# A change to a kernel

A Trainium2 kernel in raw Bass. Each change is traced through the code before it is run; then its result is given, and at the end why.

## The inputs

From the reference program:

~~~python
kernel_name = 'mk_decoder_preln_d2_seqx_r8_9af73f'
~~~

The reference program's inputs, by name, type and shape:

~~~text
x: float32 [64, 64, 128]
ctx_768: float32 [64, 64, 96]
L0_attn_W_in: float32 [512, 128]
L0_attn_conv_w: float32 [256, 1, 4]
L0_attn_conv_b: float32 [256]
L0_attn_W_x: float32 [40, 256]
L0_attn_W_dt: float32 [256, 8]
L0_attn_b_dt: float32 [256]
L0_attn_A_log: float32 [256, 16]
L0_attn_D: float32 [256]
L0_attn_W_out: float32 [128, 256]
L0_xattn_Wq: float32 [128, 128]
L0_xattn_bq: float32 [128]
L0_xattn_Wk: float32 [96, 128]
L0_xattn_bk: float32 [128]
L0_xattn_Wv: float32 [96, 128]
L0_xattn_bv: float32 [128]
L0_xattn_Wo: float32 [128, 128]
L0_xattn_bo: float32 [128]
L0_ffn_Wg: float32 [128, 8]
L0_ffn_W1: float32 [8, 128, 512]
L0_ffn_b1: float32 [8, 512]
L0_ffn_W2: float32 [8, 512, 128]
L0_ffn_b2: float32 [8, 128]
L1_attn_in_proj_weight: float32 [384, 128]
L1_attn_in_proj_bias: float32 [384]
L1_attn_out_proj_weight: float32 [128, 128]
L1_attn_out_proj_bias: float32 [128]
L1_xattn_Wq: float32 [128, 128]
L1_xattn_bq: float32 [128]
L1_xattn_Wk: float32 [96, 128]
L1_xattn_bk: float32 [128]
L1_xattn_Wv: float32 [96, 128]
L1_xattn_bv: float32 [128]
L1_xattn_Wo: float32 [128, 128]
L1_xattn_bo: float32 [128]
L1_ffn_router_w: float32 [8, 128]
L1_ffn_gate_w: float32 [8, 128, 256]
L1_ffn_gate_b: float32 [8, 256]
L1_ffn_up_w: float32 [8, 128, 256]
L1_ffn_up_b: float32 [8, 256]
L1_ffn_down_w: float32 [8, 256, 128]
L1_ffn_down_b: float32 [8, 128]
~~~

## The kernel

This version passes the check below. Parts that the changes do not touch are left out, as marked.

~~~python
import numpy as np
from contextlib import ExitStack
import concourse.bass as bass
from concourse import mybir
BATCH, SEQ, D, DC = 64, 64, 128, 96
TOKENS = BATCH * SEQ
P = 128
GROUP = 512
TILES = GROUP // P
GROUPS = TOKENS // GROUP
EXPERTS = 8
HEADS, HD = 16, 8
# ... lines 13 to 20 left out
    def __init__(self, sem, base=0):
        self.sem, self.base, self.n = sem, base, 0
# ... lines 23 to 34 left out
def bc(ap, axis, n):
    ap = ap.unsqueeze(axis)
    shape = list(ap.shape)
    shape[axis] = n
    return ap.broadcast_to(shape)
def rows(dram, g):
    return dram.rearrange("(n p) d -> p n d", p=P)[:, bass.ds(g * TILES, TILES), :]
class Memory:
# ... lines 43 to 45 left out
    def sb(self, name, shape, dt=F32):
        return self.ctx.enter_context(self.nc.sbuf_tensor(f"{self.prefix}_{name}", shape, dt))
    def ps(self, name, shape):
        return self.ctx.enter_context(self.nc.psum_tensor(f"{self.prefix}_{name}", shape, F32))
    def sem(self, name):
        self.sems.append(self.nc.alloc_semaphore(name=f"{self.prefix}_{name}"))
        return self.sems[-1]
# ... lines 53 to 72 left out
def layer_norm_moments(v, link, ln):
    v.tensor_tensor(ln.sum[:, :], ln.stats[:, :, 1], ln.stats[:, :, 4], ALU.add)
    v.tensor_tensor(ln.diff[:, :], ln.stats[:, :, 1], ln.stats[:, :, 4], ALU.subtract)
# ... lines 76 to 79 left out
def layer_norm_apply(v, x, ln, xn):
    for t in range(TILES):
        ins = v.tensor_scalar(xn[:, t, :], x[:, t, :], ln.mean[:, t:t + 1], ln.rstd[:, t:t + 1],
                              ALU.subtract, ALU.mult)
# ... lines 84 to 87 left out
def everything(t):
    return t[tuple(slice(None) for _ in t.shape)]
def sequence_rows(dram, half, g, n):
    return dram.rearrange("(s t u) d -> u s t d", u=2, t=BATCH // 2)[half, :, bass.ds(g * TILES, n * TILES), :]
def mamba_phase(nc, pre, w, src, x):
    N = 16
    RANK = 8
    TAPS = 4
    EXP_AND_LN = "natural_log_exp_and_others"
    PAD = TAPS - 1
    SEQS = GROUP // SEQ
    XD = 2 * N + RANK
    K = GROUPS * N
    CHUNKS = 4
    PER = N // CHUNKS
    DECAYS, DBXS, STATES, SCALED = 3, 4, 3, 3
    HALF = GROUP // 2
    with ExitStack() as ctx:
        m = Memory(nc, ctx, pre)
        ctx.callback(m.clear)
        ident = m.sb("ident", [P, P])
        w_in_t = m.sb("w_in_t", [D, 4, P])
        w_taps = m.sb("w_taps", [D, TAPS, 2, P])
        conv_b = m.sb("conv_b", [P, 2])
        w_x = m.sb("w_x", [P, 2, XD])
        w_dt = m.sb("w_dt", [RANK, 2, P])
        b_dt = m.sb("b_dt", [P, 2])
        a_neg = m.sb("a_neg", [P, 2, N])
        d_skip = m.sb("d_skip", [P, 2])
        w_out_t = m.sb("w_out_t", [P, 2, D])
# ... lines 118 to 121 left out
        xs = m.sb("xs", [P, 3, 2, GROUP])
# ... lines 123 to 125 left out
        e1 = m.sb("e1", [P, 2, GROUP])
        e1p = m.sb("e1p", [P, 2, GROUP])
        lnv = m.sb("lnv", [P, 2, GROUP])
        relu = m.sb("relu", [P, 2, GROUP])
        dt = m.sb("dt", [P, 2, 2, GROUP])
        u = m.sb("u", [P, 2, 2, GROUP])
        b_sb = m.sb("b_sb", [P, N, GROUP])
        dbx = m.sb("dbx", [P, DBXS, 2, GROUP])
# ... lines 134 to 139 left out
        rows_bc = nc.dram_tensor(f"{pre}_rows_bc", (2, 2 * N, GROUP), F32).ap()
        pA = m.ps("pA", [P, DECAYS, SEQS, SEQ])
        pT = m.ps("pT", [P, 2, 2, 2 * P])
        pY = m.ps("pY", [P, 2, HALF])
# ... lines 144 to 149 stand in the diff
        xd_psum, low_ready, c_psum, c_ready = m.sem("xd_psum"), m.sem("low_ready"), m.sem("c_psum"), m.sem("c_ready")
        bc_ready, bc_out = m.sem("bc_ready"), m.sem("bc_out")
        b_in = [m.sem(f"b_in{i}") for i in range(CHUNKS)]
        dt_psum, abs_ready, relu_ready = m.sem("dt_psum"), m.sem("abs_ready"), m.sem("relu_ready")
        soft_link, ln_ready = m.sem("soft_link"), m.sem("ln_ready")
        err_ready, fix_ready, dt_ready, u_ready = m.sem("err_ready"), m.sem("fix_ready"), m.sem("dt_ready"), m.sem("u_ready")
        da_ready, dbx_ready, scan_done = m.sem("da_ready"), m.sem("dbx_ready"), m.sem("scan_done")
        ta_psum, tb_psum, hc_ready, tb_used = m.sem("ta_psum"), m.sem("tb_psum"), m.sem("hc_ready"), m.sem("tb_used")
# ... lines 158 to 164 stand in the diff
            return slice((0, TILES, 2 * TILES)[part], (TILES, 2 * TILES, LANES)[part])
        def bank(name, g):
            first = {"xT": pM[:, 0, :], "x0": pM[:, 1, :], "x1": pT[:, 0, :, :].rearrange("p a b -> p (a b)"),
                     "xd": pT[:, 1, :, :].rearrange("p a b -> p (a b)"), "dt0": pM[:, 0, :], "dt1": pM[:, 1, :],
                     "c": pY[:, :, :].rearrange("p a b -> p (a b)"),
                     "z0": pT[:, 0, :, :].rearrange("p a b -> p (a b)"),
                     "z1": pT[:, 1, :, :].rearrange("p a b -> p (a b)")}
            side = {"xd": 0, "yB": 1, "dt0": 0, "dt1": 1, "c": 0, "z0": 1, "z1": 0, "xT": 1, "out": 0, "x0": 1, "x1": 0}
            if g == 0 and name in first:
                return first[name]
            if g == 1 and name == "xT":
                return pM[:, 0, :]
            return pM[:, side[name], :]
        @block.sync
        def _(sp):
            def load(g, n, sem):
                sp.dma_start(x[:, g * TILES:(g + n) * TILES, :],
# ... lines 182 to 193 stand in the diff
                sp.dma_start(rows_bc[g % 2], bc_sb[:, :]).then_inc(bc_out, 16)
                sp.wait_ge(bc_out, 16 * (g + 1))
            def load_b(g, i):
                reach(sp, dbx_ready, (g - 1) * N + (i + 1) * PER)
                sp.dma_start(b_sb[:, i * PER:(i + 1) * PER, :],
                             rows_bc[g % 2, i * PER:(i + 1) * PER, :].partition_broadcast(P)).then_inc(b_in[i], 16)
# ... lines 200 to 206 left out
        def _(pool):
# ... lines 208 to 216 left out
            def normalised(g):
                pool.wait_ge(rstd_ready, 3)
                pool.wait_ge(xT_psum, g)
                for t in range(TILES):
                    n = g * TILES + t
                    ins = pool.tensor_scalar(xn[:, t, :], xg(g)[:, t, :], ln.mean[:, n:n + 1], ln.rstd[:, n:n + 1],
                                             ALU.subtract, ALU.mult)
                ins.then_inc(xn_ready, 1)
            def soft_fix(g):
                pool.wait_ge(ln_ready, g + 1)
                pool.wait_ge(err_ready, g + 1)
                pool.tensor_tensor(lnv[:, :, :], lnv[:, :, :], e1[:, :, :], ALU.subtract).then_inc(fix_ready, 1)
            def make_u(g):
                pool.wait_ge(dt_ready, g + 1)
                pool.wait_ge(xs_ready, g + 1)
                pool.tensor_tensor(u[:, g % 2, :, :], dt[:, g % 2, :, :], xs[:, g % 3, :, :],
                                   ALU.mult).then_inc(u_ready, 1)
                pool.wait_ge(u_ready, g + 1)
# ... lines 235 to 238 left out
            def times_b(k):
                g, n = k // N, k % N
                if n % PER == 0:
                    pool.wait_ge(b_in[n // PER], 16 * (g + 1))
                reach(pool, scan_done, 2 * (k - DBXS + 1))
                if n == 12 and g + 1 < GROUPS:
                    pool.wait_ge(err_ready, g + 2)
                pool.tensor_tensor(dbx[:, k % DBXS, :, :], u[:, g % 2, :, :], bc(b_sb[:, n, :], 1, 2),
                                   ALU.mult).then_inc(dbx_ready, 1)
# ... lines 248 to 258 stand in the diff
                    gate(c - 1)
                if n == 13 and c + 1 < GROUPS:
                    soft_fix(c + 1)
                if n == 15 and c + 1 < GROUPS:
                    make_u(c + 1)
            gate(GROUPS - 1)
        @block.vector
        def _(v):
# ... lines 267 to 270 left out
            def layer_norm(part):
# ... lines 272 to 277 left out
                mean_a, mean_b = ln.stats[:, at, 1], ln.stats[:, at, 4]
                v.tensor_tensor(ln.sum[:, at], mean_a, mean_b, ALU.add)
                v.tensor_tensor(ln.diff[:, at], mean_a, mean_b, ALU.subtract)
                link(v.tensor_tensor(ln.m2[:, at], ln.stats[:, at, 2], ln.stats[:, at, 5], ALU.add))
                v.tensor_scalar(ln.mean[:, at], ln.sum[:, at], 0.5, None, ALU.mult)
# ... lines 283 to 288 stand in the diff
                for t in range(TILES):
                    n = g * TILES + t
                    ins = v.tensor_scalar(xn[:, t, :], x[:, n, :], ln.mean[:, n:n + 1], ln.rstd[:, n:n + 1],
                                          ALU.subtract, ALU.mult)
                ins.then_inc(xn_ready, 1)
                v.wait_ge(xn_ready, g + 1)
            def rounding_of_1p(g):
                v.wait_ge(soft_link, 2 * g + 2)
                v.scalar_tensor_tensor(e1[:, :, :], e1p[:, :, :], -1.0, e1[:, :, :], ALU.add,
                                       ALU.subtract).then_inc(err_ready, 1)
            def make_dt(g):
                reach(v, da_ready, 2 * (g - 1) * N)
                reach(v, u_ready, g - 1)
                v.wait_ge(fix_ready, g + 1)
                v.wait_ge(relu_ready, 2 * g + 2)
                v.tensor_tensor(dt[:, g % 2, :, :], lnv[:, :, :], relu[:, :, :], ALU.add).then_inc(dt_ready, 1)
            def scan(k, half):
                v.wait_ge(da_ready, 2 * k + half + 1)
                if half == 0:
                    v.wait_ge(dbx_ready, k + 1)
                    reach(v, ta_psum, k - STATES + 1)
                    reach(v, tb_psum, k - STATES + 1)
                v.tensor_tensor_scan(h[:, k % STATES, half, :],
                                     pA[:, (2 * k + half) % DECAYS, :, :].rearrange("p b t -> p (b t)"),
                                     dbx[:, k % DBXS, half, :], 0.0, ALU.mult, ALU.add).then_inc(scan_done, 1)
# ... lines 314 to 328 left out
            def skip_first(g):
                v.wait_ge(y_psum, (g + 1) * N)
                reach(v, o_psum, g)
                for half in range(2):
                    ins = v.scalar_tensor_tensor(y_sum[:, half, 0:HALF], xs[:, g % 3, half, 0:HALF],
                                                 d_skip[:, half:half + 1], pY[:, half, :], ALU.mult, ALU.add)
                ins.then_inc(ya_used, 1)
            def skip_last(g):
                v.wait_ge(yb_psum, g + 1)
                for half in range(2):
                    ins = v.scalar_tensor_tensor(y_sum[:, half, HALF:GROUP], xs[:, g % 3, half, HALF:GROUP],
                                                 d_skip[:, half:half + 1],
                                                 bank("yB", g)[:, half * HALF:(half + 1) * HALF], ALU.mult, ALU.add)
                ins.then_inc(y_used, 1)
            def residual(g):
                v.wait_ge(o_psum, g + 1)
                v.tensor_tensor(xg(g), bank("out", g).rearrange("p (t d) -> p t d", d=D), xg(g),
# ... lines 346 to 365 stand in the diff
                    skip_first(c - 1)
                if k < K:
                    scan(k, 0)
                    scan(k, 1)
# ... lines 370 to 375 left out
                if c + 1 < GROUPS:
                    if n == 8:
                        rounding_of_1p(c + 1)
                    if n == 12:
                        make_dt(c + 1)
            skip_first(GROUPS - 1)
            skip_last(GROUPS - 1)
            residual(GROUPS - 1)
# ... lines 384 to 392 stand in the diff
                reach(act, z_psum, 2 * g)
                reach(act, xs_psum, 2 * g)
                act.wait_ge(xT_psum, g + 1)
                act.activation(xnT[:, :, PAD:PAD + SEQ], bank("xT", g).rearrange("p (b t) -> p b t", t=SEQ),
# ... lines 397 to 404 left out
            def silu_x(g):
                reach(act, y_used, g - 2)
                reach(act, u_ready, g - 2)
                for half in range(2):
                    act.wait_ge(xs_psum, 2 * g + half + 1)
                    ins = act.activation(xs[:, g % 3, half, :], bank(f"x{half}", g), ACT.Silu,
                                         bias=conv_b[:, half:half + 1])
                ins.then_inc(xs_ready, 1)
            def copy_rows(g):
                act.wait_ge(xd_psum, g + 1)
                reach(act, dt_psum, 2 * g)
# ... lines 416 to 424 left out
                act.wait_ge(c_ready, g + 1)
            def soft_half(g, half):
                reach(act, fix_ready, g)
                reach(act, dt_ready, g)
# ... lines 429 to 439 stand in the diff
                act.wait_ge(soft_link, 2 * g + 2)
                act.activation(lnv[:, :, :], e1p[:, :, :], ACT.Ln).then_inc(ln_ready, 1)
            def decay(k, half):
                g, n = k // N, k % N
                reach(act, scan_done, 2 * k + half - DECAYS + 1)
                act.activation(pA[:, (2 * k + half) % DECAYS, :, 1:SEQ],
                               dt[:, g % 2, half, :].rearrange("p (b t) -> p b t", t=SEQ)[:, :, 1:SEQ],
                               ACT.Exp, scale=a_neg[:, half, n:n + 1]).then_inc(da_ready, 1)
            def scale_c(k, t):
                g, n = k // N, k % N
                if t == 0:
                    act.wait_ge(ta_psum, k + 1)
                    reach(act, y_psum, k - SCALED + 1)
# ... lines 453 to 458 stand in the diff
            soft_half(0, 0)
            soft_half(0, 1)
            soft_exp(0)
            logarithm(0)
            copy_c(0)
            copy_z(0, 0)
            copy_z(0, 1)
            for k in range(K + 2):
                c, n = k // N, k % N
# ... lines 468 to 473 stand in the diff
                if k < K:
                    decay(k, 1)
                if 0 <= k - 2 < K:
                    scale_c(k - 2, 1)
# ... lines 478 to 494 left out
                        logarithm(c + 1)
                    if n == 10:
                        copy_z(c + 1, 1)
                if n == 11 and c + 2 < GROUPS:
# ... lines 499 to 509 stand in the diff
                    ins = pe.transpose(bank("xT", g)[:, t * P:(t + 1) * P], xn[:, t, :], ident[:, :])
                ins.then_inc(xT_psum, 1)
            def project_z(g, half):
                if g == 0:
                    pe.wait_ge(xs_ready, 1)
                    pe.wait_ge(bc_ready, 1)
                elif half == 0:
                    pe.wait_ge(relu_ready, 2 * g + 2)
                else:
                    pe.wait_ge(c_ready, g + 1)
                pe.matmul(bank(f"z{half}", g).rearrange("p (b t) -> p b t", t=SEQ), w_in_t[:, 2 + half, :],
                          xnT[:, :, PAD:PAD + SEQ], start=True, stop=True).then_inc(z_psum, 1)
            def project_x(g, half, taps):
                for tap in taps:
                    if tap == 0:
# ... lines 525 to 530 stand in the diff
                    ins = pe.matmul(bank(f"x{half}", g).rearrange("p (b t) -> p b t", t=SEQ), w_taps[:, tap, half, :],
                                    xnT[:, :, tap:tap + SEQ], start=(tap == 0), stop=(tap == TAPS - 1))
                    if tap == TAPS - 1:
                        ins.then_inc(xs_psum, 1)
            def project_bcdt(g):
                pe.wait_ge(xs_ready, g + 1)
                for half in range(2):
                    ins = pe.matmul(bank("xd", g)[0:XD, :], w_x[:, half, :], xs[:, g % 3, half, :], start=(half == 0),
                                    stop=(half == 1))
                ins.then_inc(xd_psum, 1)
            def project_dt(g, half):
# ... lines 542 to 546 left out
                pe.matmul(bank(f"dt{half}", g), w_dt[:, half, :], dt_low[:, :], start=True, stop=True).then_inc(dt_psum, 1)
            def turn_c(g):
                pe.wait_ge(bc_ready, g + 1)
                if g >= 1:
                    pe.wait_ge(relu_ready, 2 * g + 1)
                for t in range(TILES):
                    ins = pe.matmul(bank("c", g)[:, t * N:(t + 1) * N], bc_sb[:, t * P:(t + 1) * P],
                                    ident[0:2 * N, N:2 * N], start=True, stop=True)
                ins.then_inc(c_psum, 1)
            def turn_last(k):
                pe.wait_ge(scan_done, 2 * k + 2)
                reach(pe, tb_used, k)
                for t in range(2):
                    for half in range(2):
                        ins = pe.transpose(pT[:, 1, t, half * P:(half + 1) * P],
                                           h[:, k % STATES, half, (2 + t) * P:(3 + t) * P], ident[:, :])
                ins.then_inc(tb_psum, 1)
            def turn_first(k):
# ... lines 565 to 568 left out
                for t in range(2):
                    for half in range(2):
                        ins = pe.transpose(pT[:, 0, t, half * P:(half + 1) * P],
                                           h[:, k % STATES, half, t * P:(t + 1) * P], ident[:, :])
                ins.then_inc(ta_psum, 1)
            def add_state(k):
# ... lines 575 to 582 left out
                for t in range(2):
                    for half in range(2):
                        ins = pe.matmul(pY[:, half, t * P:(t + 1) * P], hc[:, k % SCALED, t, half * P:(half + 1) * P],
                                        ident[:, :], start=False, stop=(n == N - 1 and t == 1 and half == 1))
                ins.then_inc(y_psum, 1)
            def turn_sum(g):
                pe.wait_ge(tb_used, (g + 1) * N)
                if g + 2 < GROUPS:
                    pe.wait_ge(xs_ready, g + 3)
# ... lines 592 to 595 left out
                for t in range(2):
                    for half in range(2):
                        ins = pe.transpose(bank("yB", g)[:, half * HALF + t * P:half * HALF + (t + 1) * P],
                                           acc[:, g % 2, t, half * P:(half + 1) * P], ident[:, :])
                ins.then_inc(yb_psum, 1)
            def project_out(g, tiles):
# ... lines 602 to 606 left out
                for t in tiles:
                    for half in range(2):
                        ins = pe.matmul(bank("out", g)[:, t * P:(t + 1) * P], y_sum[:, half, t * P:(t + 1) * P],
                                        w_out_t[:, half, :], start=(half == 0), stop=(half == 1))
# ... lines 611 to 618 stand in the diff
            project_z(0, 0)
            project_z(0, 1)
            turn_c(0)
            turn_x(1)
            project_x(1, 0, range(TAPS))
            project_x(1, 1, range(TAPS))
# ... lines 625 to 675 left out
def sparse_ffn_phase(nc, pre, w, src, dst, gated):
# ... lines 677 to 684 left out
    slots = nc.dram_tensor(f"{pre}_slots", (E * CAP + BLOCK, ROW), F32).ap()
    answers = nc.dram_tensor(f"{pre}_answers", (2 * TOKENS, D), F32).ap()
    with ExitStack() as ctx:
        m = Memory(nc, ctx, pre)
        ctx.callback(m.clear)
        ident = m.sb("ident", [P, P])
# ... lines 691 to 710 left out
        both = m.sb("both", [P, 2, TILES, E], BF16)
# ... lines 712 to 725 left out
        before = m.sb("before", [1, BLOCKS])
# ... lines 727 to 738 left out
        bank = m.ps("bank", [P, 8, GROUP])
# ... lines 740 to 742 left out
        consts, bf_ready, ids_done = m.sem("consts"), m.sem("bf_ready"), m.sem("ids_done")
# ... lines 744 to 760 left out
        NW = 7
# ... lines 762 to 764 left out
        def _(sp):
# ... lines 766 to 770 left out
            for buf, name in ((ident, "ident"), (wr, pre + "_wr"), (rev, "rev"), (tri, "tri"), (region, "region"),
                              (ids, "ids"), (plan, "plan")):
                sp.dma_start(everything(buf), w[name]).then_inc(consts_in, 16)
# ... lines 774 to 783 left out
            for j in range(BLOCKS):
# ... lines 785 to 796 left out
                sp.dma_start(wbuf[:, j % WBUFS, :],
                             w[pre + "_wcat"].rearrange("e p c -> p e c")[:, bass.ds(e, 1), :].rearrange(
# ... lines 799 to 811 left out
        def _(pool):
# ... lines 813 to 823 left out
            pool.wait_ge(consts_in, 16 * NW)
# ... lines 825 to 845 left out
        def _(v):
            link = linker(v, Count(chain, 0))
            def layer_norm(lo, hi):
# ... lines 849 to 852 left out
                v.tensor_tensor(diff[:, lo:hi], stats[:, lo:hi, 1], stats[:, lo:hi, 4], ALU.subtract)
# ... lines 854 to 858 left out
            def normal(g):
                v.wait_ge(rstd_ready, 1 if g == 0 else 2)
                for t in range(TILES):
                    n = g * TILES + t
                    ins = v.tensor_scalar(line[:, g, 0, t, 0:D], x[:, n, :], mean[:, n:n + 1], rstd[:, n:n + 1],
                                          ALU.subtract, ALU.mult)
                ins.then_inc(xn_ready, 1)
            def choose(g):
                v.wait_ge(lg_psum, g + 1)
                lg = bank[:, L0 + g % 2, 0:TPG].rearrange("p (t e) -> p t e", e=E)
                revt = bc(rev[:, :], 1, TILES)
                oh1, oh2 = oh[:, 0, :, :], oh[:, 1, :, :]
                link(v.tensor_reduce(max1[:, :], lg, AX.X, ALU.max))
                link(v.tensor_tensor(lgs[:, g, :, :], lg, bc(max1[:, :], 2, E), ALU.subtract))
                link(v.scalar_tensor_tensor(key1[:, :, :], lgs[:, g, :, :], 0.0, revt, ALU.is_ge, ALU.mult))
                link(v.tensor_reduce(kmax1[:, :], key1[:, :, :], AX.X, ALU.max))
                link(v.tensor_tensor(oh1, key1[:, :, :], bc(kmax1[:, :], 2, E), ALU.is_equal))
                link(v.scalar_tensor_tensor(l2[:, :, :], oh1, -3e38, lgs[:, g, :, :], ALU.mult, ALU.add))
                link(v.tensor_reduce(max2[:, g, :], l2[:, :, :], AX.X, ALU.max))
                link(v.tensor_tensor(key2[:, :, :], l2[:, :, :], bc(max2[:, g, :], 2, E), ALU.is_equal))
                link(v.tensor_tensor(key2[:, :, :], key2[:, :, :], revt, ALU.mult))
                link(v.tensor_reduce(kmax2[:, :], key2[:, :, :], AX.X, ALU.max))
                link(v.tensor_tensor(oh2, key2[:, :, :], bc(kmax2[:, :], 2, E), ALU.is_equal))
# ... lines 882 to 889 left out
            def place(g):
                v.wait_ge(rank_psum, g + 1)
                rank = bank[:, R0 + g % 2, 0:TPG].rearrange("p (t e) -> p t e", e=E)
                link(v.tensor_tensor(full[:, :, :], rank, bc(region[:, :], 1, TILES), ALU.add))
                link(v.tensor_tensor(at[:, :, :, :], oh[:, :, :, :], bc(full[:, :, :], 1, 2), ALU.mult))
# ... lines 895 to 899 left out
            v.wait_ge(consts_in, 16 * NW)
# ... lines 901 to 915 left out
            link(v.tensor_tensor(over[:, :, :], bc(count[:, :], 2, 16), bc(plan[0:1, 0:16], 1, E), ALU.is_gt))
            link(v.tensor_reduce(nblk[:, :], over[:, :, :], AX.X, ALU.add))
            link(v.tensor_tensor(upto[:, :, :], plan[0:1, 16:16 + E * E].rearrange("p (a b) -> p a b", b=E),
                                 bc(nblk[:, :], 1, E), ALU.mult))
            link(v.tensor_reduce(incl[:, :], upto[:, :, :], AX.X, ALU.add))
            turn = plan[0:1, 16 + E * E:16 + E * E + BLOCKS]
            link(v.tensor_tensor(past[:, :, :], bc(turn, 2, E), bc(incl[:, :], 1, BLOCKS), ALU.is_ge))
            link(v.tensor_reduce(which[:, :], past[:, :, :], AX.X, ALU.add))
            link(v.tensor_tensor(past[:, :, :], past[:, :, :], bc(nblk[:, :], 1, BLOCKS), ALU.mult))
            link(v.tensor_reduce(before[:, :], past[:, :, :], AX.X, ALU.add))
            link(v.tensor_tensor(before[:, :], turn, before[:, :], ALU.subtract))
# ... lines 927 to 950 left out
            def answer(j):
                v.wait_ge(y_psum, j + 1)
                reach(v, y_out[j % XBUFS], 16 * SUBS * (j // XBUFS))
                v.tensor_tensor(yblk[:, j % XBUFS, :, :],
                                bank[:, Y0 + j % 2, 0:BLOCK].rearrange("p (s d) -> p s d", d=D),
                                bc(wbuf[:, j % WBUFS, W1 + W2 + MM:WCAT], 1, SUBS), ALU.add).then_inc(y_done, 1)
# ... lines 957 to 975 left out
        def _(act):
# ... lines 977 to 982 left out
            ins = act.activation(e2[:, :], max2[:, :, :].rearrange("p g t -> p (g t)"), ACT.Exp)
            if gated:
                ins = act.activation(ex[:, :, :].rearrange("p n e -> p (n e)"),
                                     lgs[:, :, :, :].rearrange("p g t e -> p (g t e)"), ACT.Exp)
# ... lines 987 to 1010 left out
        def _(pe):
            pe.wait_ge(consts_in, 16 * NW)
            def turn_x(g):
                pe.wait_ge(xn_ready, g + 1)
                reach(pe, xnT_ready, g - 1)
                for t in range(TILES):
                    ins = pe.transpose(bank[:, T0 + g % 2, t * P:(t + 1) * P], line[:, g, 0, t, 0:D], ident[:, :])
# ... lines 1018 to 1025 left out
            def ranks(g):
# ... lines 1027 to 1030 left out
                pe.matmul(out, ones_bf[:, :], bc(carry_bf[:, g % 2, :], 1, TILES), start=False, stop=False)
                for t in range(TILES - 1):
                    ins = pe.matmul(out[:, t + 1:TILES, :], ones_bf[:, :],
                                    bc(both[:, g % 2, t, :], 1, TILES - 1 - t), start=False, stop=(t == TILES - 2))
# ... lines 1035 to 1049 left out
            def turn_block(j):
                pe.wait_ge(xblk_in[j % XBUFS], 16 * (j // XBUFS + 1))
                reach(pe, bT_ready, j - 1)
                for s in range(SUBS):
                    ins = pe.transpose(bank[:, X0 + j % 2, s * P:(s + 1) * P], xblk[:, j % XBUFS, s, 0:D], ident[:, :])
# ... lines 1055 to 1100 left out
def attention_stage(nc, m, pre, w, x, bank, ident, ctxT=None, guarded=False):
# ... lines 1102 to 1134 left out
    if guarded:
# ... lines 1136 to 1144 left out
        alt_dram = nc.dram_tensor(f"{pre}_alt_all", (BATCH, D), F32).ap()
# ... lines 1146 to 1152 left out
    w_in = m.sem("w_in")
    kv_first, kv_rest = m.sem("kv_first"), m.sem("kv_rest")
    consts, setup, bias_psum, bias_ready = m.sem("consts"), m.sem("setup"), m.sem("bias_psum"), m.sem("bias_ready")
# ... lines 1156 to 1164 left out
    names = [(wq, pre + "_wq"), (wk, pre + "_wk"), (wv, pre + "_wv"), (wo, pre + "_wo"),
             (bq, pre + "_bq"), (bk, pre + "_bk"), (mask, "mask"), (bv_col, pre + "_bv_col"), (ident, "ident")]
    if guarded:
        names += [(wv_all, pre + "_wv_all")]
    NW = len(names) + 1
# ... lines 1170 to 1172 left out
    def sync_loads(sp):
        for buf, name in names[0::2]:
            sp.dma_start(everything(buf), w[name]).then_inc(w_in, 16)
# ... lines 1176 to 1190 left out
        for half in range(2):
# ... lines 1192 to 1195 left out
    def pool_start_guarded(pool):
# ... lines 1197 to 1202 left out
        pool.memset(everything(vd), 0.0).then_inc(consts, 1)
# ... lines 1204 to 1215 left out
    def pool_start(pool):
        pool.memset(ln.minus_half[:, :], -0.5).then_inc(consts, 1)
        pool.memset(everything(vd), 0.0).then_inc(consts, 1)
# ... lines 1219 to 1226 left out
    def pool_add_bias(pool, g):
# ... lines 1228 to 1233 left out
        pool.tensor_tensor(xg(g), xg(g), bc(bias[:, :], 1, TILES), ALU.add).then_inc(xb_ready, 1)
# ... lines 1235 to 1239 left out
    def less_max(v, n):
# ... lines 1241 to 1243 left out
        if guarded:
            v.wait_ge(lim_done, n + 1)
            v.scalar_tensor_tensor(out, s, -CLAMP, bc(smax[:, n % 4, :], 2, SEQ), ALU.max,
                                   ALU.subtract).then_inc(s_used, 1)
        else:
            v.wait_ge(max_done, n + 1)
            v.tensor_tensor(out, s, bc(smax[:, n % 4, :], 2, SEQ), ALU.subtract).then_inc(s_used, 1)
# ... lines 1251 to 1253 left out
    def normalise(v, q):
# ... lines 1255 to 1260 left out
        v.tensor_tensor(on[:, g % 2, 2 * k:2 * k + 2, :].rearrange("p t (h d) -> p t h d", d=HD),
                        o[:, :, :, 0:HD], bc(rden[:, :, :], 3, HD), ALU.mult).then_inc(o_used, 1)
    def residual(v, g, link=None):
# ... lines 1264 to 1266 left out
        if guarded:
            link(ins)
            v.wait_ge(mask_ready, 1)
            ins = v.copy_predicated(xg(g).rearrange("p t d -> p (t d)"),
                                    bc(nan_mask[:, 0:1].bitcast(I32)[:, 0], 1, GROUP),
# ... lines 1272 to 1278 left out
    def vector_start(v, link, x_wait):
# ... lines 1280 to 1283 left out
        v.wait_ge(w_in, 16 * NW)
        v.tensor_scalar(bq_scaled[:, :], bq[:, :], SCALE, None, ALU.mult)
        v.tensor_copy(bv_cols[:, :], bc(bv_col[:, 0], 1, P))
        v.tensor_scalar(bk_masked[:, :], mask[:, :], bk[:, 0:1], None, ALU.mult).then_inc(setup, 1)
# ... lines 1288 to 1294 left out
    def small_constants(v):
        v.wait_ge(w_in, 16 * NW)
        v.tensor_scalar(bq_scaled[:, :], bq[:, :], SCALE, None, ALU.mult)
        v.tensor_copy(bv_cols[:, :], bc(bv_col[:, 0], 1, P))
        v.tensor_scalar(bk_masked[:, :], mask[:, :], bk[:, 0:1], None, ALU.mult).then_inc(setup, 1)
    def vector_start_guarded(v, link):
# ... lines 1301 to 1307 left out
        for g in range(GROUPS):
            reach(v, xT_psum, g - 1)
            for t in range(TILES):
                n = g * TILES + t
                ins = v.tensor_scalar(on[:, g % 2, t, :], x[:, n, :], ln.mean[:, n:n + 1], ln.rstd[:, n:n + 1],
                                      ALU.subtract, ALU.mult)
# ... lines 1314 to 1381 left out
    def exponent(act, n):
        if guarded:
            act.wait_ge(s_neg, n + 1)
            act.activation(s_sb[:, n % SLOTS, :], s_sb[:, n % SLOTS, :], ACT.Exp, scale=-1.0).then_inc(exp_done, 1)
        else:
            act.wait_ge(s_used, n + 1)
            act.activation(s_sb[:, n % SLOTS, :], s_sb[:, n % SLOTS, :], ACT.Exp).then_inc(exp_done, 1)
# ... lines 1389 to 1396 left out
    def scalar_start(act):
        for buf, name in names[1::2]:
            act.dma_start(everything(buf), w[name]).then_inc(w_in, 16)
        act.dma_start(bo[:, :], w[pre + "_bo"].partition_broadcast(P)).then_inc(w_in, 16)
    st.scalar_start = scalar_start
    def scalar_first(act):
        act.wait_ge(w_in, 16 * NW)
        act.wait_ge(setup, 1)
# ... lines 1405 to 1411 left out
    def scalar_first_guarded(act):
        act.wait_ge(w_in, 16 * NW)
        act.wait_ge(setup, 1)
# ... lines 1415 to 1460 left out
    def turn_x(pe, g):
        pe.wait_ge(xn_ready, g + 1)
        reach(pe, ot_ready, g - 2)
        for t in range(TILES):
            ins = pe.transpose(pM[:, 0, t * P:(t + 1) * P], xn[:, t, :], ident[:, :])
# ... lines 1466 to 1500 left out
    def turn_weights(pe, n):
        pe.wait_ge(exp_done, n + 1)
        reach(pe, pt_ready, n)
        for k in range(4):
            ins = pe.transpose(pPT[:, k * P:(k + 1) * P], s_sb[:, n % SLOTS, k * P:(k + 1) * P], ident[:, :])
# ... lines 1506 to 1524 left out
    def turn_o(pe, g):
# ... lines 1526 to 1528 left out
        for t in range(TILES):
            ins = pe.transpose(pM[:, 0, t * P:(t + 1) * P], on[:, g % 2, t, :], ident[:, :])
# ... lines 1531 to 1538 left out
    def tensor_start(pe):
        pe.wait_ge(w_in, 16 * NW)
# ... lines 1541 to 1544 left out
        pe.wait_ge(setup, 1)
# ... lines 1546 to 1548 left out
    def tensor_start_guarded(pe):
        pe.wait_ge(w_in, 16 * NW)
        def turned(g):
            pe.wait_ge(xn_ready, g + 1)
            reach(pe, xnT_ready, g - 1)
            for t in range(TILES):
                ins = pe.transpose(bank[:, g % 2, t * P:(t + 1) * P], on[:, g % 2, t, :], ident[:, :])
# ... lines 1556 to 1571 left out
        pe.wait_ge(setup, 1)
# ... lines 1573 to 1587 left out
    def tensor_step(pe, i, others=None):
# ... lines 1589 to 1592 left out
        if i < 2:
            for k in range(3 - i):
                pe.matmul(pPT[:, :], ident[:, :], kT[:, 0, 0, :], start=True, stop=True)
# ... lines 1596 to 1629 left out
def dispatch_stage(nc, m, pre, w, att, x, bank, ident, gated):
# ... lines 1631 to 1634 left out
    slots = nc.dram_tensor(f"{pre}_slots", (E * CAP + BLOCK, ROW), F32).ap()
# ... lines 1636 to 1652 left out
    both = m.sb("both", [P, 2, TILES, E], BF16)
# ... lines 1654 to 1667 left out
    earlier = m.sb("earlier", [1, BLOCKS])
# ... lines 1669 to 1676 left out
    consts_in, consts, bf_ready = m.sem("consts_in"), m.sem("consts"), m.sem("bf_ready")
# ... lines 1678 to 1686 left out
    names = ((wr, pre + "_wr"), (rev, "rev"), (tri, "tri"), (region, "region"), (ids, "ids"), (plan, "plan"))
    NW = len(names)
    xg = att.xg
    def sync_loads(sp):
        for buf, name in names:
            sp.dma_start(everything(buf), w[name]).then_inc(consts_in, 16)
# ... lines 1693 to 1712 left out
    def pool_start(pool):
# ... lines 1714 to 1720 left out
        pool.wait_ge(consts_in, 16 * NW)
    st.pool_start = pool_start
    def pool_normal(pool, g):
# ... lines 1724 to 1729 left out
        for t in range(TILES):
            ins = pool.tensor_scalar(line[:, g % RING, 0, t, 0:D], xg(g)[:, t, :], ln.mean[:, t:t + 1],
                                     ln.rstd[:, t:t + 1], ALU.subtract, ALU.mult)
# ... lines 1733 to 1747 left out
    def vector_start(v):
        v.wait_ge(consts, 6)
        v.wait_ge(consts_in, 16 * NW)
# ... lines 1751 to 1758 left out
    def logits_read(v, link, g):
# ... lines 1760 to 1762 left out
        v.tensor_tensor(lgs[:, g, :, :], lg, bc(max1[:, :], 2, E), ALU.subtract).then_inc(lg_read, 1)
    st.logits_read = logits_read
    def choose(v, link, g):
        revt = bc(rev[:, :], 1, TILES)
# ... lines 1767 to 1770 left out
        link(v.tensor_tensor(oh1, key1[:, :, :], bc(kmax1[:, :], 2, E), ALU.is_equal))
        link(v.scalar_tensor_tensor(l2[:, :, :], oh1, -3e38, lgs[:, g, :, :], ALU.mult, ALU.add))
        link(v.tensor_reduce(max2[:, g, :], l2[:, :, :], AX.X, ALU.max))
        link(v.tensor_tensor(key2[:, :, :], l2[:, :, :], bc(max2[:, g, :], 2, E), ALU.is_equal))
        link(v.tensor_tensor(key2[:, :, :], key2[:, :, :], revt, ALU.mult))
        link(v.tensor_reduce(kmax2[:, :], key2[:, :, :], AX.X, ALU.max))
        link(v.tensor_tensor(oh2, key2[:, :, :], bc(kmax2[:, :], 2, E), ALU.is_equal))
# ... lines 1778 to 1784 left out
    def place(v, link, g):
# ... lines 1786 to 1790 left out
        v.tensor_tensor(full[:, :, :], rank, bc(region[:, :], 1, TILES), ALU.add).then_inc(rank_read, 1)
        v.wait_ge(rank_read, g + 1)
        link(v.tensor_tensor(at[:, :, :, :], oh[:, :, :, :], bc(full[:, :, :], 1, 2), ALU.mult))
# ... lines 1794 to 1796 left out
    def vector_table(v, link):
        v.scalar_tensor_tensor(tail[:, :], region[0:1, :], FAR, count[:, :], ALU.add, ALU.add).then_inc(tail_ready, 1)
        link(v.tensor_tensor(over[:, :, :], bc(count[:, :], 2, 16), bc(plan[0:1, 0:16], 1, E), ALU.is_gt))
        link(v.tensor_reduce(nblk[:, :], over[:, :, :], AX.X, ALU.add))
        link(v.tensor_tensor(upto[:, :, :], plan[0:1, 16:16 + E * E].rearrange("p (a b) -> p a b", b=E),
                             bc(nblk[:, :], 1, E), ALU.mult))
        link(v.tensor_reduce(incl[:, :], upto[:, :, :], AX.X, ALU.add))
        turn = plan[0:1, 16 + E * E:16 + E * E + BLOCKS]
        link(v.tensor_tensor(past[:, :, :], bc(turn, 2, E), bc(incl[:, :], 1, BLOCKS), ALU.is_ge))
        link(v.tensor_reduce(which[:, :], past[:, :, :], AX.X, ALU.add))
        link(v.tensor_tensor(past[:, :, :], past[:, :, :], bc(nblk[:, :], 1, BLOCKS), ALU.mult))
# ... lines 1808 to 1884 left out
    def tensor_start(pe):
        pe.wait_ge(bf_ready, 1)
        pe.wait_ge(consts_in, 16 * NW)
    st.tensor_start = tensor_start
    return st
def expert_stage(nc, m, pre, w, d, x, bank, ident, ya, gated, homes=None):
# ... lines 1891 to 1964 left out
    def answer(v, j):
        v.wait_ge(y_psum, j + 1)
        reach(v, y_out[j % XBUFS], 16 * SUBS * (j // XBUFS))
        v.tensor_tensor(yblk[:, j % XBUFS, :, :],
                        bank[:, Y0 + j % 2, 0:BLOCK].rearrange("p (s d) -> p s d", d=D),
                        bc(wbuf[:, j % WBUFS, W1 + W2 + MM:WCAT], 1, SUBS), ALU.add).then_inc(y_done, 1)
# ... lines 1971 to 1981 left out
    def vector_sum(v, link, g, weight):
# ... lines 1983 to 1989 left out
        xs = x[:, g * TILES:(g + 1) * TILES, :]
        v.tensor_tensor(xs, ya(g)[:, :, 1, :], xs, ALU.add).then_inc(sum_done, 1)
# ... lines 1992 to 2064 left out
def cross_expert_phase(nc, apre, fpre, w, src, dst, ctxT, gated, x=None):
    LAST = STEPS + 14
    guarded = not gated
    with ExitStack() as ctx:
# ... lines 2069 to 2073 left out
        ident = ma.sb("ident", [P, P])
        bank = ma.ps("bank", [P, 8, GROUP])
# ... lines 2076 to 2094 left out
        def _(sp):
# ... lines 2096 to 2120 left out
        def _(pool):
# ... lines 2122 to 2144 left out
        def _(v):
# ... lines 2146 to 2179 left out
        def _(act):
# ... lines 2181 to 2193 left out
        def _(pe):
# ... lines 2195 to 2202 left out
def self_phase(nc, pre, w, src, dst):
    LAST = STEPS + PER + 1
    with ExitStack() as ctx:
# ... lines 2206 to 2208 left out
        ident = m.sb("ident", [P, P])
        bank = m.ps("bank", [P, 8, GROUP])
# ... lines 2211 to 2216 left out
        def _(sp):
# ... lines 2218 to 2233 left out
        def _(pool):
# ... lines 2235 to 2242 left out
        def _(v):
# ... lines 2244 to 2258 left out
        def _(act):
# ... lines 2260 to 2264 left out
        def _(pe):
# ... lines 2266 to 2296 left out
    for pre, n in (("X0", "L0_xattn_"), ("X1", "L1_xattn_")):
# ... lines 2298 to 2338 left out
~~~

## The check

Each version is built for the chip and then run in the instruction-level simulator with its race detector on. The run must end, and the outputs must be finite and agree with the reference within bounds. A version can fail by a data race, a semaphore race, a deadlock, NaN or inf, wrong values, a read of memory that it has not written, or a refusal by the build. The simulator fills memory that was never written with NaN and refuses most reads of bytes that still belong to an earlier tile.

## Change 1, to the kernel above

~~~diff
--- before.py
+++ after.py
@@ -144,6 +144,7 @@
         pM = m.ps("pM", [P, 2, GROUP])
         (w_in, x_first, x_rest, consts, chain, setup, a_exp, a_clear) = [
             m.sem(k) for k in ("w_in", "x_first", "x_rest", "consts", "chain", "setup", "a_exp", "a_clear")]
+        ident_in, taps_in, taps_ready = m.sem("ident_in"), m.sem("taps_in"), m.sem("taps_ready")
         var_ready, rstd_ready, xn_ready = m.sem("var_ready"), m.sem("rstd_ready"), m.sem("xn_ready")
         xT_psum, xnT_ready, z_psum, z_ready = m.sem("xT_psum"), m.sem("xnT_ready"), m.sem("z_psum"), m.sem("z_ready")
         xs_psum, zg_ready, xs_ready = m.sem("xs_psum"), m.sem("zg_ready"), m.sem("xs_ready")
@@ -158,7 +159,7 @@
         y_psum, ya_used, yb_psum, y_used = m.sem("y_psum"), m.sem("ya_used"), m.sem("yb_psum"), m.sem("y_used")
         y_ready, o_psum, o_done = m.sem("y_ready"), m.sem("o_psum"), m.sem("o_done")
         block = ctx.enter_context(nc.Block())
-        NW = 10
+        NW = 7
         def xg(g):
             return x[:, g * TILES:(g + 1) * TILES, :]
         def lanes(part):
@@ -182,12 +183,13 @@
                              src.rearrange("(n p) d -> p n d", p=P)[:, g * TILES:(g + n) * TILES, :]
                              ).then_inc(sem, 16)
             load(0, 1, x_first)
-            for buf, name in ((ident, "ident"), (w_in_t, "w_in_t"), (conv_b, "conv_b"), (w_x, "w_x"),
-                              (w_dt, "w_dt"), (b_dt, "b_dt"), (a_neg, "a_log"), (d_skip, "d_skip"),
-                              (w_out_t, "w_out_t")):
-                sp.dma_start(everything(buf), w[name if name == "ident" else f"{pre}_{name}"]).then_inc(w_in, 16)
             sp.dma_start(conv_w, w[pre + "_conv_w"].rearrange("a b c -> (a b c)").partition_broadcast(P)
-                         ).then_inc(w_in, 16)
+                         ).then_inc(taps_in, 16)
+            sp.dma_start(everything(w_in_t), w[f"{pre}_w_in_t"]).then_inc(taps_in, 16)
+            sp.dma_start(everything(ident), w["ident"]).then_inc(ident_in, 16)
+            for buf, name in ((conv_b, "conv_b"), (a_neg, "a_log"), (w_x, "w_x"), (w_dt, "w_dt"), (b_dt, "b_dt"),
+                              (d_skip, "d_skip"), (w_out_t, "w_out_t")):
+                sp.dma_start(everything(buf), w[f"{pre}_{name}"]).then_inc(w_in, 16)
             load(1, GROUPS - 1, x_rest)
             def send_rows(g):
                 sp.wait_ge(bc_ready, g + 1)
@@ -248,11 +250,12 @@
             rstd(0)
             rstd(1)
             rstd(2)
-            soft_fix(0)
-            make_u(0)
+            pool.wait_ge(b_in[0], 16)
+            pool.wait_ge(dbx_ready, 1)
             for k in range(K):
                 c, n = k // N, k % N
-                times_b(k)
+                if k != 0:
+                    times_b(k)
                 if n == 5 and c + 2 < GROUPS:
                     normalised(c + 2)
                 if n == 8 and c >= 1:
@@ -283,6 +286,24 @@
                 v.tensor_scalar(ln.m2[:, at], ln.m2[:, at], 1.0 / D, LN_EPS, ALU.mult, ALU.add)
                 link(v.scalar_tensor_tensor(ln.dm2[:, at], ln.diff[:, at], 0.25, ln.diff[:, at], ALU.mult, ALU.mult))
                 v.tensor_tensor(ln.var_eps[:, at], ln.m2[:, at], ln.dm2[:, at], ALU.add).then_inc(var_ready, 1)
+            def first_relu(half):
+                v.wait_ge(dt_psum, half + 1)
+                v.tensor_scalar(relu[:, half, :], bank(f"dt{half}", 0), b_dt[:, half:half + 1], 0.0, ALU.add, ALU.max
+                                ).then_inc(relu_ready, 1)
+            def first_1p():
+                v.wait_ge(soft_link, 1)
+                v.tensor_scalar(e1p[:, :, :], e1[:, :, :], 1.0, None, ALU.add).then_inc(soft_link, 1)
+            def first_products():
+                v.wait_ge(ln_ready, 1)
+                v.wait_ge(err_ready, 1)
+                v.tensor_tensor(lnv[:, :, :], lnv[:, :, :], e1[:, :, :], ALU.subtract).then_inc(fix_ready, 1)
+                make_dt(0)
+                v.wait_ge(dt_ready, 1)
+                v.wait_ge(xs_ready, 1)
+                v.tensor_tensor(u[:, 0, :, :], dt[:, 0, :, :], xs[:, 0, :, :], ALU.mult).then_inc(u_ready, 1)
+                v.wait_ge(u_ready, 1)
+                v.wait_ge(b_in[0], 16)
+                v.tensor_tensor(dbx[:, 0, :, :], u[:, 0, :, :], bc(b_sb[:, 0, :], 1, 2), ALU.mult).then_inc(dbx_ready, 1)
             def normalised(g):
                 reach(v, xT_psum, g)
                 v.wait_ge(rstd_ready, g + 1)
@@ -346,20 +367,24 @@
                                 ALU.add).then_inc(o_done, 1)
             layer_norm(0)
             normalised(0)
-            v.wait_ge(w_in, 16 * NW)
+            v.wait_ge(taps_in, 32)
             v.tensor_tensor(w_taps[:, :, :, :], conv_w.rearrange("p (a b c) -> p a b c", a=TAPS, b=2),
-                            bc(w_in_t[:, 0:2, :], 1, TAPS), ALU.mult)
+                            bc(w_in_t[:, 0:2, :], 1, TAPS), ALU.mult).then_inc(taps_ready, 1)
             v.wait_ge(a_exp, 1)
             v.tensor_scalar(a_neg[:, :, :], a_neg[:, :, :], -1.0, None, ALU.mult).then_inc(setup, 1)
             layer_norm(1)
             normalised(1)
             layer_norm(2)
+            v.wait_ge(w_in, 16 * NW)
+            first_relu(0)
+            first_relu(1)
+            first_1p()
             rounding_of_1p(0)
             v.wait_ge(xT_psum, 2)
             v.wait_ge(z_psum, 2)
             v.tensor_copy(xnT[:, :, PAD:PAD + SEQ], bank("xT", 1).rearrange("p (b t) -> p b t", t=SEQ)
                           ).then_inc(xnT_ready, 1)
-            make_dt(0)
+            first_products()
             for k in range(K + 1):
                 c, n = k // N, k % N
                 if n == 2 and c >= 1:
@@ -384,9 +409,6 @@
         @block.scalar
         def _(act):
             act.preload_act_table_set(EXP_AND_LN)
-            act.wait_ge(w_in, 16 * NW)
-            act.activation(a_neg[:, :, :], a_neg[:, :, :], ACT.Exp).then_inc(a_exp, 1)
-            act.wait_ge(setup, 1)
             act.wait_ge(consts, 3)
             act.wait_ge(a_clear, 1)
             def copy_xT(g):
@@ -429,11 +451,15 @@
                 act.wait_ge(dt_psum, 2 * g + half + 1)
                 act.activation(e1[:, half, :], bank(f"dt{half}", g), ACT.Abs, bias=b_dt[:, half:half + 1]
                                ).then_inc(abs_ready, 1)
+                if g == 0:
+                    return
                 act.activation(relu[:, half, :], bank(f"dt{half}", g), ACT.Relu, bias=b_dt[:, half:half + 1]
                                ).then_inc(relu_ready, 1)
             def soft_exp(g):
                 act.wait_ge(abs_ready, 2 * g + 2)
                 act.activation(e1[:, :, :], e1[:, :, :], ACT.Exp, scale=-1.0).then_inc(soft_link, 1)
+                if g == 0:
+                    return
                 act.wait_ge(soft_link, 2 * g + 1)
                 act.activation(e1p[:, :, :], e1[:, :, :], ACT.Identity, bias=1.0).then_inc(soft_link, 1)
             def logarithm(g):
@@ -453,6 +479,8 @@
                 act.activation(hc[:, k % SCALED, t, :], pT[:, 0, t, :], ACT.Identity,
                                scale=cT[:, g % 2, t, n:n + 1]).then_inc(hc_ready, 1)
             copy_xT(0)
+            act.wait_ge(w_in, 16 * NW)
+            act.activation(a_neg[:, :, :], a_neg[:, :, :], ACT.Exp).then_inc(a_exp, 1)
             silu_x(0)
             act.preload_act_table_set(EXP_AND_LN)
             copy_rows(0)
@@ -468,6 +496,8 @@
                 if k < K:
                     if n == 0:
                         act.wait_ge(dt_ready, c + 1)
+                    if k == 0:
+                        act.wait_ge(setup, 1)
                     decay(k, 0)
                 if 0 <= k - 2 < K:
                     scale_c(k - 2, 0)
@@ -499,11 +529,13 @@
                     copy_xT(c + 2)
         @block.tensor
         def _(pe):
-            pe.wait_ge(setup, 1)
+            pe.wait_ge(ident_in, 16)
+            pe.wait_ge(consts, 3)
             def turn_x(g):
                 pe.wait_ge(xn_ready, g + 1)
                 if g == 1:
                     pe.wait_ge(relu_ready, 1)
+                    pe.wait_ge(abs_ready, 1)
                 if g >= 2:
                     pe.wait_ge(z_ready, 2 * (g - 1) + 1)
                 for t in range(TILES):
@@ -525,6 +557,7 @@
                         pe.wait_ge(xnT_ready, g + 1)
                         if g == 1 and half == 0:
                             pe.wait_ge(relu_ready, 2)
+                            pe.wait_ge(abs_ready, 2)
                         if half == 1 and g >= 2:
                             pe.wait_ge(z_ready, 2 * g)
                             reach(pe, o_done, g - 2)
@@ -611,8 +644,10 @@
                 if tiles[-1] == TILES - 1:
                     ins.then_inc(o_psum, 1)
             turn_x(0)
+            pe.wait_ge(taps_ready, 1)
             project_x(0, 0, range(TAPS))
             project_x(0, 1, range(TAPS))
+            pe.wait_ge(w_in, 16 * NW)
             project_bcdt(0)
             project_dt(0, 0)
             project_dt(0, 1)
~~~

### Trace

1. Hunks in order.
 - Three new semaphores: `ident_in`, `taps_in`, `taps_ready`.
 - `NW` goes from 10 to 7.
 - SP loads: `conv_w` and `w_in_t` raise `taps_in`, `ident` raises `ident_in`, seven others raise `w_in`.
 - Pool drops `soft_fix(0)`, `make_u(0)` and `times_b(0)`, and waits on `b_in[0]` and `dbx_ready`.
 - Vector gains `first_relu`, `first_1p`, `first_products`; these touch `relu`, `e1p`, `lnv`, `u`, `dbx` and PSUM banks `pM[:, 0]` and `pM[:, 1]`.
 - The vector's start waits `taps_in`, raises `taps_ready`, and waits `w_in` later.
 - Scalar moves the `a_neg` Exp behind `copy_xT(0)`, skips group 0's Relu and Identity, and waits `setup` at k = 0.
 - Tensor replaces its `setup` wait by `ident_in`, `consts`, `taps_ready` and `w_in`, and gains two `abs_ready` waits.

2. Load counts. `taps_in` receives 16 from `conv_w` and 16 from `w_in_t`; `v.wait_ge(taps_in, 32)` takes the full total. `ident_in` receives 16 once. The loop names `conv_b`, `a_neg`, `w_x`, `w_dt`, `b_dt`, `d_skip`, `w_out_t`: seven, so 112 = 16 * NW. Every wait is for a full total, which is what the Trainium skill's DMA page asks before data counts as landed.

3. Does every reader of a weight still wait for it?
 - PE reads `ident` in `turn_x(0)` after `ident_in`.
 - PE reads `w_taps` after `taps_ready`, which the multiply itself raises. `w_in_t` in `project_z` is covered by the vector's wait before that.
 - `w_x` and `w_dt` are read after PE's `w_in` wait.
 - Scalar reads `conv_b` in `silu_x(0)` and `b_dt` in `soft_half` after its `w_in` wait.
 - Vector reads `b_dt` in `first_relu` after its own `w_in` wait; `d_skip` comes later on the same engine.
 - `a_neg`: Exp raises `a_exp`, the vector negates and raises `setup`, and `decay(0, 0)` follows `act.wait_ge(setup, 1)`.
 All are covered.

4. Start-up: is there a cycle? Vector: `normalised(0)`, then `taps_in`, the multiply, then `a_exp`. Scalar reaches `a_exp` after `consts`, `a_clear`, `copy_xT(0)` and `w_in`. `copy_xT(0)` needs `xT_psum` 1, and PE's `turn_x(0)` needs only `xn_ready` 1, `ident_in` and `consts`. The increment of `a_clear` is in left-out lines. PE then runs `project_x(0, ·)`, `project_bcdt(0)` after `xs_ready`, and `project_dt`. Vector's `first_relu` needs `dt_psum`, fed by that chain through `copy_rows(0)`. Nothing there waits for anything after `first_relu`, so no cycle shows.

5. After that, `first_1p` waits `soft_link` 1 from scalar and raises 2; `rounding_of_1p(0)` waits 2. Scalar's `logarithm(0)` waits 2 and raises `ln_ready`. Vector waits `xT_psum` 2: PE's `turn_x(1)` needs `relu_ready` 1 and `abs_ready` 1, both already on their way. `first_products` then waits `ln_ready` 1, `err_ready` 1, and `b_in[0]` 16, which SP's row loads provide after `bc_ready`. It proceeds.

6. Counters that change hands. Could an early increment from the second owner satisfy a wait?
 - `relu_ready`: vector makes 1 and 2, scalar 3 onwards. `soft_half(1, ·)` first does `reach(act, dt_ready, g)`, thus `dt_ready` 1, raised after the vector's relu. Ordered.
 - `soft_link`: scalar 1, vector 2, scalar 3 after `logarithm(0)` waited for 2.
 - `fix_ready`: vector 1, pool 2 after `ln_ready` 2, which follows scalar's `fix_ready` 1.
 - `u_ready`: vector 1, pool 2 after `dt_ready` 2.
 - `dbx_ready`: vector 1; pool waits for 1 before `times_b(1)` raises 2. SP's second load into `b_in[0]` waits `dbx_ready` 4, so both 16-waits lie before it.
 No semaphore race shows.

7. Pool at k = 1: `times_b(1)` reads `u[:, 0]` and `b_sb[:, 1, :]`. It waited `b_in[0]` 16, and `dbx_ready` 1 follows the vector's `v.wait_ge(u_ready, 1)`. The slot is `dbx[:, 1]`. At k = 4, `scan_done` 2 guards slot 0, which the vector wrote and scanned itself. A middle trip, k = 20, takes the unchanged path, and the last, k = 127, likewise. `scan(0, 0)` waits `dbx_ready` 1.

8. Same-engine reads of fresh data on vector: `e1` by `soft_link`, `lnv` by `fix_ready` in `make_dt(0)`, `dt` by `v.wait_ge(dt_ready, 1)`, `u` by `v.wait_ge(u_ready, 1)`, `relu` by `relu_ready` 2. Each has its semaphore. Overwrites of `e1`, `e1p` and `relu` for group 1 come after scalar's `fix_ready` 1 and `dt_ready` 1.

9. Operands: `first_relu` is a `tensor_scalar` with one PSUM tensor, a `[P, 1]` pointer and an immediate, output to SBUF: legal. The arithmetic max(dt + b, 0) equals Relu with bias, so values hold.

10. PSUM banks. `bank("dt0", 0)` is `pM[:, 0, :]`, 512 fp32 = 2 KiB, exactly one bank; `dt1` is the next. Before, Abs and Relu both ran on scalar, in queue order. Now scalar does `act.wait_ge(dt_psum, 2 * g + half + 1)` and Abs from `pM[:, 0]`, while vector does `v.wait_ge(dt_psum, half + 1)` and reads `pM[:, 0]`, over all four quadrants. Does a line order the two reads? Both wait on the same `dt_psum` value. `first_relu` does not wait for `abs_ready`, and Abs does not wait for `relu_ready`. Vector's preceding work, `layer_norm(2)` and the `w_in` wait, gives no order against Abs.

11. The Trainium skill's PSUM page says a ScalarE read and a VectorE read of one bank and quadrant at once raise the collision error and mostly return wrong data. The same holds for `pM[:, 1]` with half = 1. The added `abs_ready` waits order only PE's later writes behind both readers; they leave the readers unordered against each other.

12. PE's overwrites: `turn_x(1)` writes `pM[:, 0]` after `relu_ready` 1 and `abs_ready` 1; `project_x(1, 0)` writes `pM[:, 1]` after both reach 2. Closed. `consts` 3 is the count scalar already waits for, and the left-out `conv_w` storage is written before `taps_ready` and read before any later group 0 product.

13. Weighing: loads, counters, deadlock, operands and stale reads all close. One place stays open: scalar and vector reading `pM[:, 0]` and `pM[:, 1]` with nothing between them, a bank conflict possible on ordinary schedules. Whether the detector reports two reads is the uncertainty, since no bytes are written. The forecast is a data race at `first_relu` against `soft_half(0, ·)`, with a pass quite possible.

Verdict before the run: it fails with a data race (chance of passing: 50 in 100).

### Result

The version failed with a data race.

~~~text
PsumBankConflict: PSUM bank conflict (core 0): Activation READ(M_pM) and the earlier DVE READ(M_pM) both use PSUM bank 6, partitions 0-31, and nothing orders them: the earlier instruction is DVE instruction #65 and engine Activation is only synchronized with DVE instructions through #17.
Prior Instruction I-649 : DVE TensorScalarPtr wait:S[M_dt_psum]>=1 out=[dt.float32@M_relu_set:[[1024, 128], [1, 512]]] in=[dt.float32@M_pM_set:[[1024, 128], [1, 512]], dt.float32@M_b_dt_set:[[2, 128], [1, 1]], 0] op0=AluOpType.add reverse0=False op1=AluOpType.max reverse1=False apply_transpose=False is_tensor_scalar_addr=False is_scalar_tensor_tensor=False is_tensor_tensor_scan=False negate_second_output=False  update:S[M_relu_ready]++1
Current Instruction I-2342 : ACT Activation wait:S[M_dt_psum]>=1 out=[dt.float32@M_e1_set:[[1024, 128], [1, 512]]] in=[dt.float32@M_pM_set:[[1024, 128], [1, 512]], dt.float32@M_b_dt_set:[[2, 128], [1, 1]], 1, 0] func=ActivationFunctionType.Abs  update:S[M_abs_ready]++1
~~~

## Trying a fix

Step 10 found this fault: DVE #65, `first_relu`, and the Activation `Abs` in `soft_half` both read bank 6 after only `dt_psum` >= 1; Activation is synchronized only through DVE #17. A repair must order both halves' reads. Making `first_relu` wait for `abs_ready` does so without cancelling the move of Relu.

~~~diff
--- before.py
+++ after.py
@@ -289,4 +289,5 @@
             def first_relu(half):
                 v.wait_ge(dt_psum, half + 1)
+                v.wait_ge(abs_ready, half + 1)
                 v.tensor_scalar(relu[:, half, :], bank(f"dt{half}", 0), b_dt[:, half:half + 1], 0.0, ALU.add, ALU.max
                                 ).then_inc(relu_ready, 1)
~~~

Each vector read now follows the completed `Abs` on its bank, for `half` 0 and 1. The two `Abs` increments come in order from one engine, and group 1's come after `fix_ready` 1 and `dt_ready` 1. No printed scalar wait before `soft_half(0, 1)` needs `first_relu`, so a deadlock is unlikely. Tensor's overwrites still wait for both readers. The remaining risk is a fault hidden behind this first message, perhaps through the left-out `conv_w` storage; a pass is more likely. Chance of passing: 86 in 100.

The patched version passed the check.

The run confirms that ordering each vector read after `Abs` on the same half removes the reported conflict, and that no later fault shows in the simulator; the patched version was not run on a chip. The patch cures the fault and gives up only the overlap of the two reads of one bank. `first_relu(0)` may still run beside `Abs` of half 1. The forecast's doubt about `conv_w` rested on left-out lines, and so did part of its argument against a deadlock: parts of `copy_rows` and `project_dt` are not printed.

## Why change 1 failed

The deciding rule is in the Trainium skill's PSUM page: two engines must not access one bank and quadrant at once, reads against reads included. Before the change, scalar made both reads of each dt bank, Abs and then Relu, on one in-order queue. A chip would be exposed too: the page reports the collision error and mostly wrong data for ScalarE and VectorE reads that overlap (this kernel not run on one).

The trace in hindsight. The forecast of a data race was right, at even odds. Steps 10 and 11 decided it, and they hold. One slip is in step 8, which lists `e1` under `soft_link`: the vector's own fresh `e1` is the output of `rounding_of_1p(0)`, and `first_products` reads it after `v.wait_ge(err_ready, 1)`, while `soft_link` 2 covers `e1p`. Both reads are covered, so the conclusion of step 8 stands. The doubt in step 13, whether the detector reports two reads, is settled: it does. Step 4 rested on left-out lines for `a_clear`, and step 12 for where `conv_w` is stored. The patched version, which differs in one added wait, passed, and this supports the closings on counters and start-up order in the simulator.

To carry over. When one of two reads of a PSUM bank moves from one engine to another, check that a semaphore, or a chain of them, orders the two readers against each other wherever they touch the same quadrant of the bank; a wait by both on the same producer does not.
